# Last token tile's third-layer activations transposed on TensorE through PSUM instead of by DMA, with the tail reordered

A Trainium2 kernel in raw Bass, reviewed for correctness before it was run.

## The reference

~~~python
import numpy as np
import jax
import jax.numpy as jnp
def _softmax(x, axis=-1):
    return jax.nn.softmax(x, axis=axis)
def _gelu(x):
    return jax.nn.gelu(x, approximate=True)
def _silu(x):
    return jax.nn.silu(x)
def _sigmoid(x):
    return jax.nn.sigmoid(x)
def _layernorm(x, axis=-1, eps=1e-05):
    m = jnp.mean(x, axis=axis, keepdims=True)
    v = jnp.var(x, axis=axis, keepdims=True)
    return (x - m) / jnp.sqrt(v + eps)
def _scatter_add(tgt, idx, src, axis=0):
    return tgt.at[idx].add(src)
def _segment_sum(src, seg, n):
    return jax.ops.segment_sum(src, seg, n)
kernel_name = 'mk_xattn_ffn_d1_seqx_r4_453614'
def setup_inputs(seed: int=0):
    np.random.seed(seed)
    _w = jnp.asarray
    def _rec_inputs():
        import jax
        import jax.numpy as jnp
        _rk = jax.random.key(seed)
        x = -0.000125 + 0.9999 * jax.random.normal(jax.random.fold_in(_rk, 1), (8, 512, 512), jnp.float32)
        _lenS = 512 - jax.random.randint(jax.random.fold_in(_rk, 7), (8,), 0, max(1, 512 // 4) + 1, jnp.int32)
        _lenS2 = 64 - jax.random.randint(jax.random.fold_in(_rk, 8), (8,), 0, max(1, 64 // 4) + 1, jnp.int32)
        _ctx_2048P = jax.random.normal(jax.random.fold_in(_rk, 11), (8, 16, 512), jnp.float32)
        _ctx_2048c = jax.random.dirichlet(jax.random.fold_in(_rk, 511), 0.3 * jnp.ones((16,), jnp.float32), (8, 64))
        _ctx_2048t = jnp.einsum('bsk,bkd->bsd', _ctx_2048c, _ctx_2048P)
        _ctx_2048t = _ctx_2048t * jax.lax.rsqrt(jnp.mean(jnp.square(_ctx_2048t)) + 1e-12) * 0.953939
        ctx_2048 = -0.000514642 + 1.00011 * (_ctx_2048t + 0.3 * jax.random.normal(jax.random.fold_in(_rk, 611), (8, 64, 512), jnp.float32))
        _validS = jnp.arange(512)[None, :] < _lenS[:, None]
        _validS2 = jnp.arange(64)[None, :] < _lenS2[:, None]
        _causal = jnp.tril(jnp.ones((512, 512), dtype=bool))
        mask_BxS2_bk0 = jnp.logical_not(jnp.broadcast_to(_validS2[:, :], (8, 64)))
        return (x, ctx_2048, mask_BxS2_bk0)
    x, ctx_2048, mask_BxS2_bk0 = _rec_inputs()
    def _L0_xattn_setup():
        import jax, jax.numpy as jnp
        import numpy as np
        key = jax.random.key(seed)
        k1, k2, k3 = jax.random.split(key, 3)
        B, S, D, M = (8, 512, 512, 128)
        hidden_states = jax.random.normal(k1, (B, S, D), dtype=jnp.float32)
        memory_tokens = jax.random.normal(k2, (B, M, D), dtype=jnp.float32)
        memory_mask = jax.random.randint(k3, (B, M), 0, 2).astype(jnp.bool_)
        return {'hidden_states': hidden_states, 'memory_tokens': memory_tokens, 'memory_mask': memory_mask}
    _L0_xattn_all = _L0_xattn_setup()
    _L0_xattn_in = {k: v for k, v in _L0_xattn_all.items() if k in ()}
    del _L0_xattn_all
    def _L0_ffn_setup():
        import jax, jax.numpy as jnp
        import numpy as np
        EPS = 1e-08
        def _rmsnorm(x, g):
            return g * (x * jax.lax.rsqrt(jnp.mean(x * x, axis=-1, keepdims=True) + EPS))
        def _act_quant(x):
            scale = 127.0 / jnp.clip(jnp.max(jnp.abs(x), axis=-1, keepdims=True), 0.0001, None)
            y = jnp.clip(jnp.round(x * scale), -128, 127) / scale
            return x + jax.lax.stop_gradient(y - x)
        def _ternary_quant(w):
            s = jnp.mean(jnp.abs(w))
            wq = jnp.round(jnp.tanh(w / (s + EPS))) * jnp.arctanh(s)
            return w + jax.lax.stop_gradient(wq - w)
        def _linear_bit(x, w, g):
            xq = _act_quant(_rmsnorm(x, g))
            wq = _ternary_quant(w)
            return jnp.einsum('bsd,od->bso', xq, wq)
        key = jax.random.key(seed)
        k = jax.random.split(key, 4)
        B, S, D, H = (4, 512, 512, 2048)
        std_up = float(np.sqrt(2.0 / (D + H)))
        std_dn = float(np.sqrt(2.0 / (H + D)))
        return {'x': jax.random.normal(k[0], (B, S, D), dtype=jnp.float32), 'w1': jax.random.normal(k[1], (H, D), dtype=jnp.float32) * std_up, 'g1': jnp.ones((D,), dtype=jnp.float32), 'w2': jax.random.normal(k[2], (H, D), dtype=jnp.float32) * std_up, 'g2': jnp.ones((D,), dtype=jnp.float32), 'w3': jax.random.normal(k[3], (D, H), dtype=jnp.float32) * std_dn, 'g3': jnp.ones((H,), dtype=jnp.float32)}
    _L0_ffn_all = _L0_ffn_setup()
    _L0_ffn_in = {k: v for k, v in _L0_ffn_all.items() if k in ('w1', 'g1', 'w2', 'g2', 'w3', 'g3')}
    del _L0_ffn_all
    return {'x': x, 'ctx_2048': ctx_2048, 'mask_BxS2_bk0': mask_BxS2_bk0, 'L0_ffn_w1': _L0_ffn_in['w1'], 'L0_ffn_g1': _L0_ffn_in['g1'], 'L0_ffn_w2': _L0_ffn_in['w2'], 'L0_ffn_g2': _L0_ffn_in['g2'], 'L0_ffn_w3': _L0_ffn_in['w3'], 'L0_ffn_g3': _L0_ffn_in['g3']}
def reference(x, ctx_2048, mask_BxS2_bk0, L0_ffn_w1, L0_ffn_g1, L0_ffn_w2, L0_ffn_g2, L0_ffn_w3, L0_ffn_g3):
    import jax
    import jax.numpy as jnp
    def _L0_xattn_ref(hidden_states, memory_tokens, memory_mask):
        import jax, jax.numpy as jnp
        import numpy as np
        B, S, D = hidden_states.shape
        scale = 1.0 / jnp.sqrt(jnp.asarray(D, hidden_states.dtype))
        scores = jnp.einsum('bsd,bmd->bsm', hidden_states, memory_tokens) * scale
        neg_inf = jnp.asarray(-1e+30, scores.dtype)
        scores = jnp.where(memory_mask[:, None, :], scores, neg_inf)
        attn = jax.nn.softmax(scores, axis=-1)
        readout = jnp.einsum('bsm,bmd->bsd', attn, memory_tokens)
        valid_b = jnp.any(memory_mask, axis=-1)
        out = jnp.where(valid_b[:, None, None], readout, jnp.zeros_like(readout))
        return out
    def _L0_ffn_ref(x, w1, g1, w2, g2, w3, g3):
        import jax, jax.numpy as jnp
        import numpy as np
        EPS = 1e-08
        def _rmsnorm(x, g):
            return g * (x * jax.lax.rsqrt(jnp.mean(x * x, axis=-1, keepdims=True) + EPS))
        def _act_quant(x):
            scale = 127.0 / jnp.clip(jnp.max(jnp.abs(x), axis=-1, keepdims=True), 0.0001, None)
            y = jnp.clip(jnp.round(x * scale), -128, 127) / scale
            return x + jax.lax.stop_gradient(y - x)
        def _ternary_quant(w):
            s = jnp.mean(jnp.abs(w))
            wq = jnp.round(jnp.tanh(w / (s + EPS))) * jnp.arctanh(s)
            return w + jax.lax.stop_gradient(wq - w)
        def _linear_bit(x, w, g):
            xq = _act_quant(_rmsnorm(x, g))
            wq = _ternary_quant(w)
            return jnp.einsum('bsd,od->bso', xq, wq)
        swish = jax.nn.silu(_linear_bit(x, w1, g1))
        x_v = _linear_bit(x, w2, g2)
        h = swish * x_v
        return _linear_bit(h, w3, g3)
    x = x + _L0_xattn_ref(_layernorm(x, axis=-1), ctx_2048, mask_BxS2_bk0)
    x = x + _L0_ffn_ref(_layernorm(x, axis=-1), L0_ffn_w1, L0_ffn_g1, L0_ffn_w2, L0_ffn_g2, L0_ffn_w3, L0_ffn_g3)
    return x
_drawn_inputs = setup_inputs
def setup_inputs(seed=0):
    import zlib
    import numpy as np
    out = dict(_drawn_inputs(seed))
    spreads = {'L0_ffn_g1': (1.0, 0.2), 'L0_ffn_g2': (1.0, 0.2), 'L0_ffn_g3': (1.0, 0.2)}
    factors = {}
    for name, (base, spread) in spreads.items():
        noise = np.random.default_rng([zlib.crc32(name.encode()), seed]).standard_normal(out[name].shape)
        drawn = base * np.exp(spread * noise) if base else spread * noise
        out[name] = jnp.asarray(drawn.astype(out[name].dtype))
    for name, factor in factors.items():
        out[name] = (out[name] * factor).astype(out[name].dtype)
    return out
~~~

## The kernel before

This version passed the check below.

Parts that the change does not touch are left out, as marked.

~~~python
from contextlib import ExitStack
import concourse.bass as bass
from concourse import mybir
ALU = mybir.AluOpType
ACT = mybir.ActivationFunctionType
AX_X = mybir.AxisListType.X
F32 = mybir.dt.float32
BF16 = mybir.dt.bfloat16
U8 = mybir.dt.uint8
F16 = mybir.dt.float16
P = 128
NEG = 1e30
LN_EPS = 1e-5
RMS_EPS = 1e-8
ACT_MAX_FLOOR = 1e-4
QMAX = 127.0
MAGIC = 1.5 * 2.0 ** 23
QUANTUM = 2.0 ** -24
def bit_ffn_xattn(nc, x, xT, ctx_rows, mask, maskT, w1T, w2T, w3T, g1, g2, g3, out):
    B, S, D = x.shape
    M = ctx_rows.shape[1]
    H = g3.shape[0]
    KD = D // P
    KH = H // P
    TPB = S // P
    NT = B * TPB
    NCH = 4
    CH = H // NCH
    HB = 8
    HALF = HB * P
    NHALF = H // HALF
    WC = 4
    WN = D * H // P // WC
    SPLIT = B // 2
    assert CH == 512 and KD * 2 == HB and TPB == 4 and 2 * M == P and D == 512
    with ExitStack() as ctx:
        def sb(name, shape, dt=F32):
            return ctx.enter_context(nc.sbuf_tensor(name, shape, dt))
        def ps(name, shape, dt=F32):
            return ctx.enter_context(nc.psum_tensor(name, shape, dt))
        def sem(name):
            return ctx.enter_context(nc.semaphore(name))
        X = sb("X", [P, NT * D])
        stageA = X[:, SPLIT * TPB * D:]
        stageB = sb("stageB", [P, KD * H])
        W1q = sb("W1q", [P, NCH, KD, CH], F16)
        W2q = sb("W2q", [P, NCH, KD, CH], F16)
        W3q = sb("W3q", [P, KH, D], F16)
        xTs = sb("xTs", [P, KD, TPB, P])
        g12b = sb("g12b", [P, 2, D])
# ... lines 51 to 60 left out
        mbias = sb("mbias", [P, B, M])
        maskf = junk[:, 0:2 * B * M].bitcast(F32).rearrange("p (b m) -> p b m", b=B)
        mcol = sb("mcol", [M, B])
        valid = sb("valid", [P, B])
        xstat = sb("xstat", [P, TPB, 6])
        xmv = sb("xmv", [P, TPB, 2])
        xsum = sb("xsum", [P, TPB])
        xnm = sb("xnm", [P, TPB])
        xss = sb("xss", [P, TPB])
        xve = sb("xve", [P, TPB])
        xrs = sb("xrs", [P, TPB])
        rs = sb("rs", [P, TPB])
        sm = sb("sm", [P, TPB, M])
        smax = sb("smax", [P, TPB])
        sd = sb("sd", [P, TPB, M])
        prob = sb("prob", [P, TPB, M])
        psum_p = sb("psum_p", [P, TPB])
        rinv = sb("rinv", [P, TPB])
        rval = sb("rval", [P, TPB])
        probT = sb("probT", [P, TPB // 2, P])
        mhalf = sb("mhalf", [P, TPB])
        ones = sb("ones", [P, P])
        identf = sb("identf", [P, P])
        wabs = sb("wabs", [P, 3, WC])
        wsum = sb("wsum", [P, 3])
        ws = sb("ws", [P, 3])
        wse = sb("wse", [P, 3])
        winv = sb("winv", [P, 3])
        junk_a = sb("junk_a", [P, D], BF16)
        junk_x = sb("junk_x", [P, TPB, D], BF16)
        ser = sb("ser", [P, 3])
        sqr = sb("sqr", [P, 3])
        arg = sb("arg", [P, 2, 3])
        lns = sb("lns", [P, 2, 3])
        low = sb("low", [P, 3])
        high = sb("high", [P, 3])
        wc = sb("wc", [P, 3])
        x1sum = sb("x1sum", [P, TPB])
        anm = sb("anm", [P, 1])
        avs = sb("avs", [P, 1])
        avk = sb("avk", [P, 1])
        ak = sb("ak", [P, 1])
        ga = sb("ga", [P, 2, D])
        am = sb("am", [P, 2])
        aa = [sb(f"aa{i}", [P, 2]) for i in range(2)]
        ar = sb("ar", [P, 2])
        af = sb("af", [P, 2])
        NZ = 4
        asc = [sb(f"asc{i}", [P, 2]) for i in range(NZ)]
        asq = [sb(f"asq{i}", [P, 1]) for i in range(NZ)]
        c12 = sb("c12", [P, 2 * D], F16)
        q12T = [sb(f"q12T{i}", [P, HB, P], F16) for i in range(2)]
        sg = [sb(f"sg{i}", [P, CH]) for i in range(2)]
        hp, gh0, gh1 = (stageB[:, i * H:(i + 1) * H] for i in range(3))
        gh = (gh0, gh1)
        q3T = stageB[:, 3 * H:3 * H + H // 2].bitcast(F16).rearrange("p (k q) -> p k q", q=P)
        c3 = stageB[:, 3 * H + H // 2:4 * H].bitcast(F16)
        hss = sb("hss", [P, NHALF])
        hm = sb("hm", [P, NCH])
        hs1 = sb("hs1", [P, 1])
        hm1 = sb("hm1", [P, 1])
        hve = sb("hve", [P, 1])
        hk = sb("hk", [P, 1])
        hkk = sb("hkk", [P, 1])
        ha = [sb(f"ha{i}", [P, 1]) for i in range(2)]
        hr = sb("hr", [P, 1])
        hf = sb("hf", [P, 1])
        hsc = sb("hsc", [P, 1])
        S1 = [ps(f"S1_{i}", [P, CH]) for i in range(2)]
        S2 = [ps(f"S2_{i}", [P, CH]) for i in range(2)]
        DN = ps("DN", [P, D])
        R = [ps(f"R{i}", [P, D]) for i in range(2)]
        CT = ps("CT", [P, KD * M])
        s_const_ones = sem("const_ones")
        s_const_mhalf = sem("const_mhalf")
        s_ident_zero = sem("ident_zero")
        s_ident_f = sem("ident_f")
        s_mask_in = sem("mask_in")
        s_mask_f = sem("mask_f")
        s_mask_ready = sem("mask_ready")
        s_valid_ready = sem("valid_ready")
        s_gain3_in = sem("gain3_in")
        s_gains_in = sem("gains_in")
        s_ctxc_in = sem("ctxc_in")
        s_ctxr_in = sem("ctxr_in")
        s_xT_in = sem("xT_in")
        s_x_in = sem("x_in")
        s_w1_abs = sem("w1_abs")
        s_w2_abs = sem("w2_abs")
        s_w3_abs = sem("w3_abs")
        s_w_tot = sem("w_tot")
        s_w_totred = sem("w_totred")
        s_w_mean = sem("w_mean")
        s_w_eps = sem("w_eps")
        s_w_inv = sem("w_inv")
        s_w1_tanh = sem("w1_tanh")
        s_w2_tanh = sem("w2_tanh")
        s_w3_tanh = sem("w3_tanh")
        s_w1_q = sem("w1_q")
        s_w2_q = sem("w2_q")
        s_w3_q = sem("w3_q")
# ... lines 162 to 197 left out
        s_a_f = sem("a_f")
        s_a_sc = sem("a_sc")
        s_a_sq = sem("a_sq")
        s_c12_made = sem("c12_made")
        s_q12_in = sem("q12_in")
        s_up1_ps = sem("up1_ps")
        s_up2_ps = sem("up2_ps")
        s_silu_made = sem("silu_made")
        s_hp_made = sem("hp_made")
        s_sq_made = sem("sq_made")
        s_gh_made = sem("gh_made")
        s_gh_max = sem("gh_max")
        s_h_sum = sem("h_sum")
        s_h_max = sem("h_max")
        s_h_ve = sem("h_ve")
        s_h_k = sem("h_k")
        s_h_kk = sem("h_kk")
        s_h_a = sem("h_a")
        s_h_r = sem("h_r")
        s_h_f = sem("h_f")
        s_h_sc = sem("h_sc")
        s_c3_made = sem("c3_made")
        s_q3_in = [sem(f"q3_in_{h}") for h in range(NHALF)]
        s_down_ps = sem("down_ps")
        s_x2_made = sem("x2_made")
        s_stored = sem("stored")
        w_in = [[sem(f"w{i + 1}_in_{k}") for k in range(WC)] for i in range(3)]
        def xtile(t):
            return X[:, bass.ds(t * D, D)]
        W1f = W1q[:, :, :, :].rearrange("p c k n -> p (c k n)")
        W2f = W2q[:, :, :, :].rearrange("p c k n -> p (c k n)")
        W3f = W3q[:, :, :].rearrange("p k n -> p (k n)")
        block = ctx.enter_context(nc.Block())
        def batches(eng, slot):
            def four(b, **kw):
                for j in range(TPB):
                    slot(b, j, **kw)
            four(0, first=True, attn=True, prep=True)
            with eng.Fori(1, B - 2) as b:
                four(b, attn=True, prep=True)
            four(B - 2, attn=True)
            four(B - 1, last=True)
        def later(t, n=1):
            return not (isinstance(t, int) and t < n)
        @block.sync
        def _(sp):
            def load_ctxc(a):
# ... lines 245 to 274 left out
            def transpose_3(t, h):
                sp.wait_ge(s_c3_made, NHALF * t + h + 1)
                sp.nop(nofuse=True)
                if later(t):
                    sp.wait_ge(s_down_ps, t)
                sp.nop(nofuse=True)
                sp.dma_start_transpose(q3T[:, h * HB:(h + 1) * HB, :], c3[:, h * HALF:(h + 1) * HALF])\
                    .then_inc(s_q3_in[h], 16)
            def store(b, j, t):
# ... lines 284 to 309 left out
            load_x(1)
            def slot(b, j, first=False, last=False, attn=False, prep=False):
                t = b * TPB + j
                if not (last and j == TPB - 1):
                    transpose_12(t + 1, (j + 1) % 2)
                if first and j == 0:
                    load_w3(2)
                    load_w3(3)
                    load_x(2)
                else:
                    for h in range(NHALF):
                        transpose_3(t - 1, h)
                if first and j == 2:
                    sp.wait_ge(s_w3_q, WC)
                if not (first and j < 2):
                    if j < 2:
                        store(b - 1, j + TPB - 2, t - 2)
                    else:
                        store(b, j - 2, t - 2)
                if prep and j == 0:
                    load_ctxc(b + 2)
                    if not first:
                        load_x(b + 2)
                if prep and j == 1:
                    load_xT(b + 2)
                if prep and j == 3:
                    load_ctxr(b + 2)
            batches(sp, slot)
            for h in range(NHALF):
                transpose_3(NT - 1, h)
            for j in range(TPB - 2, TPB):
                store(B - 1, j, NT - TPB + j)
            sp.wait_ge(s_stored, 16 * NT)
        @block.gpsimd
        def _(pool):
            nc.gpsimd.memset(identf[:, :], 0.0).then_inc(s_ident_zero, 1)
            nc.gpsimd.memset(mhalf[:, :], -0.5).then_inc(s_const_mhalf, 1)
            pool.wait_ge(s_ident_zero, 1)
            nc.gpsimd.affine_select(out=identf[:, :], in_=identf[:, :], compare_op=ALU.not_equal, fill=1.0, base=0,
                                    pattern=[[-1, P]], channel_multiplier=1).then_inc(s_ident_f, 1)
            pool.wait_ge(s_const_mhalf, 1)
            def attention_mean(a):
                pool.wait_ge(s_x_sum, TPB * (a - 1))
                if later(a, 3):
                    pool.wait_ge(s_x_ss, TPB * (a - 2))
                pool.nop(nofuse=True)
                nc.gpsimd.tensor_scalar(xnm[:, :], xsum[:, :], -1.0 / D, 0.0, ALU.mult, ALU.add).then_inc(s_x_nm, 1)
            def attention(a):
                if later(a, 2):
                    pool.wait_ge(s_x_ss, TPB * (a - 1))
                    var, scale = xss[:, :], 1.0 / D
                else:
                    pool.wait_ge(s_x_mv, a + 1)
# ... lines 363 to 404 left out
            def gain_3(t, n, q):
                pool.wait_ge(s_hp_made, NCH * t + n + 1)
                if later(t, 2):
                    pool.wait_ge(s_c3_made, NHALF * (t - 2) + n * NHALF // NCH + 1)
                elif later(t) and n == 0:
                    pool.wait_ge(s_w2_q, 3)
                part = slice(n * CH, (n + 1) * CH)
                nc.gpsimd.tensor_tensor(gh[q][:, part], hp[:, part], g3b[:, part], ALU.mult).then_inc(s_gh_made, 1)
            def stage_h_root(t, z):
                pool.wait_ge(s_sq_made, NHALF * (t + 1))
                nc.gpsimd.tensor_tensor(hs1[:, :], hss[:, 0:1], hss[:, 1:2], ALU.add).then_inc(s_h_sum, 1)
                pool.wait_ge(s_h_sum, t + 1)
# ... lines 417 to 462 left out
            pool.wait_ge(s_gain3_in, 16)
            def slot(b, j, first=False, last=False, attn=False, prep=False):
                t = b * TPB + j
                ahead = not (last and j >= TPB - 2)
                old = not (first and j == 0)
                if first and j == 1:
                    arctanh_args(2)
                if old:
                    gain_3(t - 1, 3, (j - 1) % 2)
                    stage_h_root(t - 1, (j - 1) % NZ)
                elif first:
                    pool.wait_ge(s_w2_q, 2)
                if ahead:
                    stage_a_mean(t + 2, (j + 2) % TPB)
                if not (last and j == TPB - 1):
                    quantize_12(t + 1)
                    stage_a_worth(t + 1, (j + 1) % NZ)
# ... lines 480 to 482 left out
                gain_3(t, 1, j % 2)
                if attn and j == 0 and not first:
                    attention(b + 1)
                gain_3(t, 2, j % 2)
# ... lines 487 to 493 left out
            batches(pool, slot)
            gain_3(NT - 1, 3, (NT - 1) % 2)
            stage_h_root(NT - 1, (NT - 1) % NZ)
        @block.scalar
        def _(act):
            def attention_ccT(a):
                act.wait_ge(s_ccT_ps, a + 1)
                if later(a):
                    act.wait_ge(s_scores_ps, a)
                nc.scalar.copy(ccT[:, :, :].rearrange("p k m -> p (k m)"), CT[:, :]).then_inc(s_ccT_made, 1)
            def attention_exp(a):
                act.wait_ge(s_rs_made, a + 1)
                act.wait_ge(s_sd_made, a + 1)
                if later(a):
                    act.wait_ge(s_probT_ps, a)
                for j in range(TPB):
                    nc.scalar.activation(prob[:, j, :], sd[:, j, :], ACT.Exp, scale=rs[:, j:j + 1],
                                         accum_out=psum_p[:, j:j + 1]).then_inc(s_prob_made, 1)
            def attention_probT(a):
                act.wait_ge(s_probT_ps, a + 1)
                nc.scalar.copy(probT[:, :, :].rearrange("p i q -> p (i q)"), R[0][:, 0:TPB // 2 * P])\
                    .then_inc(s_probT_made, 1)
            def x_sum(a, j):
                if j == 0:
                    act.wait_ge(s_x_in, 16 * (a + 1))
                    if later(a, 3):
                        act.wait_ge(s_x_ve, a)
                    act.nop(nofuse=True)
                nc.scalar.activation(junk_x[:, j, :], xtile(a * TPB + j), ACT.Copy, accum_out=xsum[:, j:j + 1])\
                    .then_inc(s_x_sum, 1)
            def x_square(a, j):
                if j == 0:
                    act.wait_ge(s_x_nm, a - 1)
                    act.nop(nofuse=True)
                nc.scalar.activation(junk_x[:, j, :], xtile(a * TPB + j), ACT.Square, bias=xnm[:, j:j + 1],
                                     accum_out=xss[:, j:j + 1]).then_inc(s_x_ss, 1)
# ... lines 530 to 532 left out
            def stage_a_var(t):
                act.wait_ge(s_a_nm, t + 1)
                if later(t):
                    act.wait_ge(s_a_vk, t)
                nc.scalar.activation(junk_a[:, :], xtile(t), ACT.Square, bias=anm[:, :], accum_out=avs[:, :])\
                    .then_inc(s_a_vs, 1)
            def quantize_3(t, h, q):
                if later(t):
                    act.wait_ge(s_q3_in[h], 16 * t)
                elif h == 0:
                    act.wait_ge(s_w2_q, WC)
                act.wait_ge(s_h_f, t + 1)
                part = slice(h * HALF, (h + 1) * HALF)
                nc.scalar.activation(c3[:, part], gh[q][:, part], ACT.Copy, scale=hf[:, :]).then_inc(s_c3_made, 1)
            def silu(t, n, z):
                if n == 0:
                    act.wait_ge(s_a_sc, t + 1)
                if later(t) or n >= 2:
                    act.wait_ge(s_hp_made, NCH * t + n - 1)
                act.wait_ge(s_up1_ps, NCH * t + n + 1)
                nc.scalar.activation(sg[n % 2][:, :], S1[n % 2][:, :], ACT.Silu, scale=asc[z][:, 0:1])\
                    .then_inc(s_silu_made, 1)
            def square(t, h):
                act.wait_ge(s_hp_made, NCH * t + (h + 1) * NCH // NHALF)
                if later(t):
                    act.wait_ge(s_h_sum, t)
                nc.scalar.activation(junk[:, h * HALF:(h + 1) * HALF], hp[:, h * HALF:(h + 1) * HALF], ACT.Square,
                                     accum_out=hss[:, h:h + 1]).then_inc(s_sq_made, 1)
            def weight_abs(i, src, k, done):
                act.wait_ge(w_in[i][k], 16)
                unused = (W1f, W2f, W3f)[i]
                nc.scalar.activation(unused[:, k * WN:(k + 1) * WN], src[:, k * WN:(k + 1) * WN], ACT.Abs,
                                     accum_out=wabs[:, i, k:k + 1]).then_inc(done, 1)
            def weight_tanh(i, src, k, done):
                act.wait_ge(s_w_inv, i + 1)
                chunk = src[:, k * WN:(k + 1) * WN]
                nc.scalar.activation(chunk, chunk, ACT.Tanh, scale=winv[:, i:i + 1]).then_inc(done, 1)
            def logs(c0, c1, n):
                act.wait_ge(s_coef_arg, 2 * c1)
                nc.scalar.activation(lns[:, :, c0:c1], arg[:, :, c0:c1], ACT.Ln).then_inc(s_coef_ln, 1)
            attention_ccT(0)
# ... lines 574 to 586 left out
            weight_tanh(1, stageB[:, :], 1, s_w2_tanh)
            stage_a_var(1)
            logs(0, 2, 1)
            def slot(b, j, first=False, last=False, attn=False, prep=False):
                t = b * TPB + j
                old = not (first and j == 0)
                silu(t, 0, j % NZ)
                if old:
                    square(t - 1, 1)
                if attn and j == 0:
                    attention_ccT(b + 1)
                if first and j == 1:
                    logs(2, 3, 2)
                if attn and j == 1:
                    attention_exp(b + 1)
                if first and j == 1:
                    weight_tanh(2, stageA, 0, s_w3_tanh)
                if not old:
                    weight_tanh(1, stageB[:, :], 2, s_w2_tanh)
                if prep and j >= 2:
                    two(x_sum if j == 2 else x_square, b + 2, 0)
                if not (last and j >= TPB - 2):
                    stage_a_var(t + 2)
                silu(t, 1, j % NZ)
                if attn and j == 1:
                    attention_probT(b + 1)
                if not old:
                    weight_tanh(1, stageB[:, :], 3, s_w2_tanh)
                    weight_abs(2, stageA, 1, s_w3_abs)
                if prep and j == 2:
                    two(x_sum, b + 2, 2)
                if attn and j == 0 and not first:
                    two(x_square, b + 1, 2)
                busy = attn and j in (0, 2)
                if not busy:
                    silu(t, 2, j % NZ)
                if old:
                    for h in range(NHALF):
                        quantize_3(t - 1, h, (j - 1) % 2)
                if busy:
                    silu(t, 2, j % NZ)
                silu(t, 3, j % NZ)
                square(t, 0)
                if not old:
                    for k in range(2, WC):
                        weight_abs(2, stageA, k, s_w3_abs)
                if first and j == 1:
                    weight_tanh(2, stageA, 1, s_w3_tanh)
                if first and j == 1:
                    for k in range(2, WC):
                        weight_tanh(2, stageA, k, s_w3_tanh)
            batches(act, slot)
            square(NT - 1, 1)
            for h in range(NHALF):
                quantize_3(NT - 1, h, (NT - 1) % 2)
        @block.vector
        def _(dve):
            def attention_cc(a):
                dve.wait_ge(s_ctxc_in, 16 * (a + 1))
                nc.vector.bn_stats(cstat[:, :], ctxc[:, :]).then_inc(s_cc_stat, 1)
                dve.wait_ge(s_cc_stat, a + 1)
                dve.nop(nofuse=True)
                nc.vector.bn_aggr(cmean[:, :], cstat[:, :]).then_inc(s_cc_mean, 1)
                dve.wait_ge(s_cc_mean, a + 1)
                if later(a):
                    dve.wait_ge(s_ccT_ps, a)
                nc.vector.tensor_scalar(cc[:, :], ctxc[:, :], cmean[:, 0:1], mcol[:, bass.ds(a, 1)],
                                        ALU.subtract, ALU.mult).then_inc(s_cc_made, 1)
            def attention_xstat(a):
                dve.wait_ge(s_x_in, 16 * (a + 1))
                if later(a):
                    dve.wait_ge(s_x_mv, a)
                for j in range(TPB):
                    nc.vector.bn_stats(xstat[:, j, :], xtile(a * TPB + j)).then_inc(s_x_stat, 1)
                dve.wait_ge(s_x_stat, TPB * (a + 1))
                if later(a):
                    dve.wait_ge(s_x_ve, a)
                dve.nop(nofuse=True)
                for j in range(TPB):
# ... lines 666 to 720 left out
            def gate(t, n):
                dve.wait_ge(s_silu_made, NCH * t + n + 1)
                dve.wait_ge(s_up2_ps, NCH * t + n + 1)
                if later(t):
                    dve.wait_ge(s_sq_made, NHALF * (t - 1) + n * NHALF // NCH + 1)
                nc.vector.tensor_tensor(hp[:, n * CH:(n + 1) * CH], sg[n % 2][:, :], S2[n % 2][:, :], ALU.mult)\
                    .then_inc(s_hp_made, 1)
            def max_3(t, n, q):
                dve.wait_ge(s_gh_made, NCH * t + n + 1)
                nc.vector.tensor_reduce(hm[:, n:n + 1], gh[q][:, n * CH:(n + 1) * CH], AX_X, ALU.max,
                                        apply_absolute_value=True).then_inc(s_gh_max, 1)
            def stage_h_factor(t, z, q):
# ... lines 733 to 742 left out
                if later(t):
                    dve.wait_ge(s_c3_made, NHALF * t)
                nc.vector.tensor_scalar(hf[:, :], hr[:, :], hkk[:, :], QMAX * QUANTUM, ALU.mult, ALU.mult)\
                    .then_inc(s_h_f, 1)
            def worth_3(t, q):
                if later(t):
                    dve.wait_ge(s_x2_made, t)
                nc.vector.tensor_scalar(hsc[:, :], ha[q][:, :], wc[:, 2:3], None, ALU.mult).then_inc(s_h_sc, 1)
            def result(t):
                dve.wait_ge(s_down_ps, t + 1)
                dve.wait_ge(s_h_sc, t + 1)
                xt = xtile(t)
                nc.vector.scalar_tensor_tensor(out=xt, in0=DN[:, :], scalar=hsc[:, :], in1=xt, op0=ALU.mult,
                                               op1=ALU.add).then_inc(s_x2_made, 1)
            def weight_abs(i, src, k, done):
                dve.wait_ge(w_in[i][k], 16)
                nc.vector.tensor_reduce(wabs[:, i, k:k + 1], src[:, k * WN:(k + 1) * WN], AX_X, ALU.add,
                                        apply_absolute_value=True).then_inc(done, 1)
            def weight_mean(i):
                n = i + 1
                dve.wait_ge(s_w_tot, n)
                nc.vector.tensor_reduce(wsum[:, i:n], DN[:, 0:WC], AX_X, ALU.add).then_inc(s_w_totred, 1)
                dve.wait_ge(s_w_totred, n)
                nc.vector.tensor_scalar(ws[:, i:n], wsum[:, i:n], 1.0 / (D * H), None, ALU.mult).then_inc(s_w_mean, 1)
                nc.vector.tensor_scalar(wse[:, i:n], wsum[:, i:n], 1.0 / (D * H), RMS_EPS, ALU.mult, ALU.add).then_inc(s_w_eps, 1)
                dve.wait_ge(s_w_eps, n)
                nc.vector.reciprocal(winv[:, i:n], wse[:, i:n]).then_inc(s_w_inv, 1)
            def weight_round(src, dst, k, done_tanh, done):
                dve.wait_ge(done_tanh, k + 1)
                nc.vector.tensor_scalar(dst[:, k * WN:(k + 1) * WN], src[:, k * WN:(k + 1) * WN], MAGIC, MAGIC,
                                        ALU.add, ALU.subtract).then_inc(done, 1)
            nc.vector.memset(ones[:, :], 1.0).then_inc(s_const_ones, 1)
            dve.wait_ge(s_mask_in, 32)
            nc.vector.tensor_copy(mcol[:, :], mask8T[:, :]).then_inc(s_mask_ready, 1)
            nc.vector.tensor_scalar(mbias[:, :, :].rearrange("p b m -> p (b m)"), mask8[:, :], NEG, -NEG,
                                    ALU.mult, ALU.add).then_inc(s_mask_ready, 1)
            nc.vector.tensor_copy(maskf[:, :, :].rearrange("p b m -> p (b m)"), mask8[:, :]).then_inc(s_mask_f, 1)
            dve.wait_ge(s_mask_ready, 2)
            attention_cc(0)
            dve.wait_ge(s_mask_f, 1)
            nc.vector.tensor_reduce(valid[:, :], maskf[:, :, :], AX_X, ALU.max).then_inc(s_valid_ready, 1)
            dve.wait_ge(s_valid_ready, 1)
            attention_xstat(0)
            attention_softmax(0)
            attention_norm(0)
            weight_abs(0, stageA, 3, s_w1_abs)
            weight_mean(0)
            weight_abs(1, stageB[:, :], 0, s_w2_abs)
            attention_x1(0, 0)
            weight_round(stageA, W1f, 0, s_w1_tanh, s_w1_q)
            weight_abs(1, stageB[:, :], 1, s_w2_abs)
            dve.wait_ge(s_gains_in, 32)
            stage_a_gain(0)
            stage_a_max(0)
            stage_a_factor(0, 0)
            weight_round(stageA, W1f, 1, s_w1_tanh, s_w1_q)
# ... lines 799 to 807 left out
            stage_a_factor(1, 1)
            def slot(b, j, first=False, last=False, attn=False, prep=False):
                t = b * TPB + j
                ahead = not (last and j >= TPB - 2)
                if first and j == 1:
                    weight_mean(2)
                gate(t, 0)
                if not (first and j == 0):
                    max_3(t - 1, 3, (j - 1) % 2)
                    stage_h_factor(t - 1, (j - 1) % NZ, (j - 1) % 2)
# ... lines 818 to 821 left out
                if first and j == 0:
                    weight_abs(2, stageA, 0, s_w3_abs)
                    weight_round(stageB[:, :], W2f, 3, s_w2_tanh, s_w2_q)
                old = not (first and j < 2)
                if old and j == 1:
                    worth_3(t - 2, j % 2)
                    result(t - 2)
                gate(t, 1)
                if old and j != 1:
                    worth_3(t - 2, j % 2)
                    result(t - 2)
                if attn and j < 3:
                    stage_a_max(t + 2)
                gate(t, 2)
                if ahead and not (attn and j < 3):
                    stage_a_max(t + 2)
                max_3(t, 0, j % 2)
# ... lines 839 to 843 left out
                if attn and j == 0:
                    attention_softmax(b + 1)
                max_3(t, 1, j % 2)
                if ahead:
                    stage_a_factor(t + 2, j % 2)
                if attn and j == 1:
                    attention_norm(b + 1)
                if prep and j == 2:
                    attention_cc(b + 2)
                if attn and j == 3:
                    attention_x1(b + 1, 1)
                if first and j == 1:
                    weight_round(stageA, W3f, 1, s_w3_tanh, s_w3_q)
                max_3(t, 2, j % 2)
                if attn and j == 1:
                    attention_x1(b + 1, 0)
                if first and j == 1:
                    for k in range(2, WC):
                        weight_round(stageA, W3f, k, s_w3_tanh, s_w3_q)
                    dve.wait_ge(s_coef_ready, 2)
            batches(dve, slot)
            max_3(NT - 1, 3, (NT - 1) % 2)
            stage_h_factor(NT - 1, (NT - 1) % NZ, (NT - 1) % 2)
            for t in range(NT - 2, NT):
                worth_3(t, t % 2)
                result(t)
        @block.tensor
        def _(pe):
            pe.wait_ge(s_ident_f, 1)
            pe.wait_ge(s_const_ones, 1)
            def attention_ccT(a):
                pe.wait_ge(s_cc_made, a + 1)
                if later(a):
                    pe.wait_ge(s_ccT_made, a)
                pe.nop(nofuse=True)
                for k in range(KD):
                    mm = nc.tensor.transpose(CT[:, k * M:(k + 1) * M], cc[:, k * P:(k + 1) * P], identf[0:M, 0:M])
                mm.then_inc(s_ccT_ps, 1)
            def attention_scores(a):
                pe.wait_ge(s_ccT_made, a + 1)
                if later(a):
                    pe.wait_ge(s_x1_made, TPB * a)
                pe.wait_ge(s_xT_in, 16 * (a + 1))
                for j in range(TPB):
                    for k in range(KD):
                        mm = nc.tensor.matmul(R[1][:, j * M:(j + 1) * M], xTs[:, k, j, :], ccT[:, k, :],
                                              start=(k == 0), stop=(k == KD - 1))
                mm.then_inc(s_scores_ps, 1)
            def attention_probT(a):
                pe.wait_ge(s_prob_made, TPB * (a + 1))
                for i in range(TPB // 2):
                    mm = nc.tensor.transpose(R[0][:, i * P:(i + 1) * P],
                                             prob[:, 2 * i:2 * i + 2, :].rearrange("p j m -> p (j m)"), identf[:, :])
                mm.then_inc(s_probT_ps, 1)
            def attention_readout(a, i):
                if i == 0:
                    pe.wait_ge(s_probT_made, a + 1)
                    pe.wait_ge(s_ctxr_in, 32 * (a + 1))
                else:
                    pe.wait_ge(s_x1_made, TPB * a + 2)
                for e in range(2):
                    mm = nc.tensor.matmul(R[e][:, :], probT[e * M:(e + 1) * M, i, :], ctxr[e * M:(e + 1) * M, :],
                                          start=True, stop=True)
                mm.then_inc(s_ro_ps, 1)
            def weight_total(i, done):
                pe.wait_ge(done, WC)
                if i > 0:
                    pe.wait_ge(s_w_totred, i)
                nc.tensor.matmul(DN[:, 0:WC], ones[:, :], wabs[:, i, :], start=True, stop=True).then_inc(s_w_tot, 1)
            def up(t, n, q):
                if n == 0:
                    pe.wait_ge(s_q12_in, 16 * (t + 1))
                for i, (bank, w, wq, done, used) in enumerate(((S1, W1q, s_w1_q, s_up1_ps, s_silu_made),
                                                               (S2, W2q, s_w2_q, s_up2_ps, s_hp_made))):
                    if later(t) or n >= 2:
                        pe.wait_ge(used, NCH * t + n - 1)
                    if not later(t):
                        pe.wait_ge(wq, n + 1)
                    for k in range(KD):
                        mm = nc.tensor.matmul(bank[n % 2][:, :], q12T[q][:, i * KD + k, :], w[:, n, k, :],
                                              start=(k == 0), stop=(k == KD - 1))
                    mm.then_inc(done, 1)
            def down(t):
                if later(t):
                    pe.wait_ge(s_x2_made, t)
                for k in range(KH):
                    if k % HB == 0:
                        pe.wait_ge(s_q3_in[k // HB], 16 * (t + 1))
                    if not later(t) and k % (KH // WC) == 0:
                        pe.wait_ge(s_w3_q, k // (KH // WC) + 1)
                    mm = nc.tensor.matmul(DN[:, :], q3T[:, k, :], W3q[:, k, :], start=(k == 0), stop=(k == KH - 1))
                mm.then_inc(s_down_ps, 1)
            attention_ccT(0)
            attention_scores(0)
            attention_probT(0)
            weight_total(0, s_w1_abs)
            for i in range(2):
                attention_readout(0, i)
            weight_total(1, s_w2_abs)
            def slot(b, j, first=False, last=False, attn=False, prep=False):
                t = b * TPB + j
                q = j % 2
                a = b + 1
                up(t, 0, q)
                if attn and j == 0:
                    attention_ccT(a)
                if first and j == 1:
                    weight_total(2, s_w3_abs)
                if not (first and j < 2):
                    down(t - 2)
                up(t, 1, q)
                if attn and j == 0:
                    attention_scores(a)
                if attn and j == 1:
                    attention_probT(a)
                if attn and j == 2:
                    attention_readout(a, 1)
                up(t, 2, q)
                up(t, 3, q)
                if attn and j == 1:
                    attention_readout(a, 0)
                if first and j == 1:
                    pe.wait_ge(s_w_totred, 3)
            batches(pe, slot)
            down(NT - 2)
            down(NT - 1)
def kernel(**inputs):
    import numpy as np
    import concourse.bacc as bacc
    from concourse.bass_utils import run_bass_kernel_spmd
    P_ = 128
    x = np.asarray(inputs["x"])
    Bn, Sn, Dn = x.shape
    Tn = Sn // P_
    mask = np.asarray(inputs["mask_BxS2_bk0"])
    def blocks(w, chunks):
        K, N = w.shape
        w = w.reshape(K // P_, P_, chunks, N // chunks).transpose(1, 2, 0, 3)
        return np.ascontiguousarray(w).reshape(P_, K // P_ * N)
    arrays = {
        "x": np.ascontiguousarray(x),
        "xT": np.ascontiguousarray(x.reshape(Bn, P_, Tn, Dn // P_, P_).transpose(0, 4, 3, 2, 1)).reshape(Bn, P_, Dn // P_ * Sn),
        "ctx": np.ascontiguousarray(inputs["ctx_2048"]),
        "mask": np.ascontiguousarray(mask).reshape(-1),
        "maskT": np.ascontiguousarray(mask.T),
        "w1T": blocks(np.asarray(inputs["L0_ffn_w1"]).T, 4),
        "w2T": blocks(np.asarray(inputs["L0_ffn_w2"]).T, 4),
        "w3T": blocks(np.asarray(inputs["L0_ffn_w3"]).T, 1),
        "g1": np.ascontiguousarray(inputs["L0_ffn_g1"]),
        "g2": np.ascontiguousarray(inputs["L0_ffn_g2"]),
        "g3": np.ascontiguousarray(inputs["L0_ffn_g3"]),
    }
    nc = bacc.Bacc("TRN2", target_bir_lowering=False, num_devices=1)
    args = [nc.dram_tensor(f"in_{n}", a.shape, mybir.dt.from_np(a.dtype), kind="ExternalInput").ap()
            for n, a in arrays.items()]
    out = nc.dram_tensor("out_x2", (Bn, Sn, Dn), F32, kind="ExternalOutput").ap()
# ... lines 1000 to 1003 left out
~~~

## The change

For the final tile nothing is left to hide the latency of the two DMA transposes that turn `c3` into `q3T`. TensorE now transposes `c3` in fp16 into the two `S1` banks, which are idle by then. VectorE copies three quarters of the result into `q3T` and ScalarE the fourth. The quantization of tile 30 is also moved earlier on ScalarE in the last slot, so its DMA transpose starts sooner, and `down` for the last tile starts quarter by quarter.

~~~diff
--- before.py
+++ after.py
@@ -80,8 +80,9 @@
         probT = sb("probT", [P, TPB // 2, P])
         mhalf = sb("mhalf", [P, TPB])
         ones = sb("ones", [P, P])
         identf = sb("identf", [P, P])
+        ident16 = sb("ident16", [P, P], F16)
         wabs = sb("wabs", [P, 3, WC])
         wsum = sb("wsum", [P, 3])
         ws = sb("ws", [P, 3])
         wse = sb("wse", [P, 3])
@@ -130,12 +131,14 @@
         S2 = [ps(f"S2_{i}", [P, CH]) for i in range(2)]
         DN = ps("DN", [P, D])
         R = [ps(f"R{i}", [P, D]) for i in range(2)]
         CT = ps("CT", [P, KD * M])
+        q3P = [S1[h][:, :].bitcast(F16) for h in range(2)]
         s_const_ones = sem("const_ones")
         s_const_mhalf = sem("const_mhalf")
         s_ident_zero = sem("ident_zero")
         s_ident_f = sem("ident_f")
+        s_ident_h = sem("ident_h")
         s_mask_in = sem("mask_in")
         s_mask_f = sem("mask_f")
         s_mask_ready = sem("mask_ready")
         s_valid_ready = sem("valid_ready")
@@ -217,8 +220,11 @@
         s_h_f = sem("h_f")
         s_h_sc = sem("h_sc")
         s_c3_made = sem("c3_made")
         s_q3_in = [sem(f"q3_in_{h}") for h in range(NHALF)]
+        s_q3_ps = sem("q3_ps")
+        s_q3_dve = sem("q3_dve")
+        s_q3_act = sem("q3_act")
         s_down_ps = sem("down_ps")
         s_x2_made = sem("x2_made")
         s_stored = sem("stored")
         w_in = [[sem(f"w{i + 1}_in_{k}") for k in range(WC)] for i in range(3)]
@@ -334,10 +340,8 @@
                     load_xT(b + 2)
                 if prep and j == 3:
                     load_ctxr(b + 2)
             batches(sp, slot)
-            for h in range(NHALF):
-                transpose_3(NT - 1, h)
             for j in range(TPB - 2, TPB):
                 store(B - 1, j, NT - TPB + j)
             sp.wait_ge(s_stored, 16 * NT)
         @block.gpsimd
@@ -606,8 +610,12 @@
                 if prep and j >= 2:
                     two(x_sum if j == 2 else x_square, b + 2, 0)
                 if not (last and j >= TPB - 2):
                     stage_a_var(t + 2)
+                closing = last and j == TPB - 1
+                if closing:
+                    for h in range(NHALF):
+                        quantize_3(t - 1, h, (j - 1) % 2)
                 silu(t, 1, j % NZ)
                 if attn and j == 1:
                     attention_probT(b + 1)
                 if not old:
@@ -619,9 +627,9 @@
                     two(x_square, b + 1, 2)
                 busy = attn and j in (0, 2)
                 if not busy:
                     silu(t, 2, j % NZ)
-                if old:
+                if old and not closing:
                     for h in range(NHALF):
                         quantize_3(t - 1, h, (j - 1) % 2)
                 if busy:
                     silu(t, 2, j % NZ)
@@ -638,8 +646,10 @@
             batches(act, slot)
             square(NT - 1, 1)
             for h in range(NHALF):
                 quantize_3(NT - 1, h, (NT - 1) % 2)
+            act.wait_ge(s_q3_ps, 2)
+            nc.scalar.copy(q3T[:, 3 * HB // 2:, :].rearrange("p k q -> p (k q)"), q3P[1][:, CH:]).then_inc(s_q3_act, 1)
         @block.vector
         def _(dve):
             def attention_cc(a):
                 dve.wait_ge(s_ctxc_in, 16 * (a + 1))
@@ -771,8 +781,10 @@
                 dve.wait_ge(done_tanh, k + 1)
                 nc.vector.tensor_scalar(dst[:, k * WN:(k + 1) * WN], src[:, k * WN:(k + 1) * WN], MAGIC, MAGIC,
                                         ALU.add, ALU.subtract).then_inc(done, 1)
             nc.vector.memset(ones[:, :], 1.0).then_inc(s_const_ones, 1)
+            dve.wait_ge(s_ident_f, 1)
+            nc.vector.tensor_copy(ident16[:, :], identf[:, :]).then_inc(s_ident_h, 1)
             dve.wait_ge(s_mask_in, 32)
             nc.vector.tensor_copy(mcol[:, :], mask8T[:, :]).then_inc(s_mask_ready, 1)
             nc.vector.tensor_scalar(mbias[:, :, :].rearrange("p b m -> p (b m)"), mask8[:, :], NEG, -NEG,
                                     ALU.mult, ALU.add).then_inc(s_mask_ready, 1)
@@ -863,11 +875,17 @@
                     dve.wait_ge(s_coef_ready, 2)
             batches(dve, slot)
             max_3(NT - 1, 3, (NT - 1) % 2)
             stage_h_factor(NT - 1, (NT - 1) % NZ, (NT - 1) % 2)
-            for t in range(NT - 2, NT):
-                worth_3(t, t % 2)
-                result(t)
+            worth_3(NT - 2, NT % 2)
+            result(NT - 2)
+            for i in range(3):
+                if i % 2 == 0:
+                    dve.wait_ge(s_q3_ps, i // 2 + 1)
+                nc.vector.tensor_copy(q3T[:, i * HB // 2:(i + 1) * HB // 2, :].rearrange("p k q -> p (k q)"),
+                                      q3P[i // 2][:, i % 2 * CH:(i % 2 + 1) * CH]).then_inc(s_q3_dve, 1)
+            worth_3(NT - 1, (NT - 1) % 2)
+            result(NT - 1)
         @block.tensor
         def _(pe):
             pe.wait_ge(s_ident_f, 1)
             pe.wait_ge(s_const_ones, 1)
@@ -922,13 +940,26 @@
                     for k in range(KD):
                         mm = nc.tensor.matmul(bank[n % 2][:, :], q12T[q][:, i * KD + k, :], w[:, n, k, :],
                                               start=(k == 0), stop=(k == KD - 1))
                     mm.then_inc(done, 1)
-            def down(t):
+            def turn_3(t):
+                pe.wait_ge(s_ident_h, 1)
+                for h in range(NHALF):
+                    pe.wait_ge(s_c3_made, NHALF * t + h + 1)
+                    for k in range(HB):
+                        mm = nc.tensor.transpose(q3P[h][:, k * P:(k + 1) * P], c3[:, (h * HB + k) * P:(h * HB + k + 1) * P],
+                                                 ident16[:, :])
+                    mm.then_inc(s_q3_ps, 1)
+            def down(t, turned=False):
                 if later(t):
                     pe.wait_ge(s_x2_made, t)
                 for k in range(KH):
-                    if k % HB == 0:
+                    if turned:
+                        if k == 3 * HB // 2:
+                            pe.wait_ge(s_q3_act, 1)
+                        elif k % (HB // 2) == 0:
+                            pe.wait_ge(s_q3_dve, k // (HB // 2) + 1)
+                    elif k % HB == 0:
                         pe.wait_ge(s_q3_in[k // HB], 16 * (t + 1))
                     if not later(t) and k % (KH // WC) == 0:
                         pe.wait_ge(s_w3_q, k // (KH // WC) + 1)
                     mm = nc.tensor.matmul(DN[:, :], q3T[:, k, :], W3q[:, k, :], start=(k == 0), stop=(k == KH - 1))
@@ -965,9 +996,10 @@
                 if first and j == 1:
                     pe.wait_ge(s_w_totred, 3)
             batches(pe, slot)
             down(NT - 2)
-            down(NT - 1)
+            turn_3(NT - 1)
+            down(NT - 1, True)
 def kernel(**inputs):
     import numpy as np
     import concourse.bacc as bacc
     from concourse.bass_utils import run_bass_kernel_spmd
~~~

## The check

The check is the build for the chip, then a run in the instruction-level simulator with its race detector on. The run must end, and the outputs must be finite and agree with the reference within bounds. The ways it can end:

A. it passes
B. a data race: two accesses to the same memory (SBUF, PSUM or DRAM) that nothing orders, a PSUM bank conflict among them
C. a semaphore race: a wait that different increments can meet, or an increment or clear that is not ordered with a wait and can change what the wait sees
D. deadlock or hang: instructions wait on each other for ever, whether the build finds the cycle, the simulator stops, or the run times out
E. NaN or inf turns up in an output or on the way
F. wrong values: finite, but they differ from the reference by more than the check allows
G. a read of memory that was never written or still holds another tile's data, or an access out of bounds
H. the build refuses the kernel: no space, an operand or instruction that the hardware rules do not allow, or a check of the builder such as low-precision accumulation
I. the chip stops the program with an error

## The review, before the run

Constants: NT = 32, NHALF = 2, HB = 8, KH = 16, CH = 512. The last tile is t = 31.

**Layout.** `q3P[h]` is one 2 KiB bank seen as 1024 fp16, which is eight blocks of 128. Block `h*HB+k` goes to columns `k*P`.
- VectorE copies i = 0, 1, 2 fill `q3T` blocks 0-3, 4-7 and 8-11 from bank 0 low, bank 0 high and bank 1 low.
- ScalarE fills blocks 12-15 from `q3P[1][:, CH:]`. All 16 blocks are covered once.
- `out[p, q] = c3[q, k*128+p]` matches the K order of `W3q`.

**Dtypes and numerics.** Input, identity and output of the transpose are all fp16. `c3` holds small integers times 2^-24, which are fp16 subnormals. The matmul in `down` already reads such values and `quantize_3` already writes them, and fp32 holds them exactly. Both copies should preserve them.

**`S1` reuse.** Before `turn_3` writes, `silu(31, 3)` must have read its bank. The chain is `s_silu_made`, `gate`, `s_hp_made`, `gain_3`, `s_gh_made`, `max_3`, `s_h_f`, `quantize_3`, then `s_c3_made` 63 and 64 on TensorE. Safe.

**`c3`.** `quantize_3(31, h)` waits `s_q3_in[h]` for 496. SP still issues transposes 0 to 30, which gives 31·16 = 496. Safe.

**`q3T` write after read.** VectorE copies follow `result(30)`, which waits `s_down_ps` 31. ScalarE waits `s_q3_ps` 2, raised by TensorE after `down(30)` in program order, and matmuls complete in order. Safe.

**Counts.**
- `s_q3_ps` reaches 2, `s_q3_dve` reaches 3 and `s_q3_act` reaches 1.
- `down(31, True)` waits `s_q3_dve` 1, 2, 3 at k = 0, 4, 8 and `s_q3_act` at k = 12.
- It also waits `s_x2_made` 31, from `result(30)`, before overwriting `DN`.

**Deadlock.** The `closing` move puts `quantize_3(30)` before `silu(31, 1)`. It needs `s_h_f` 31, hence `gate(31, 0)`, `gain_3(30, 3)` and `square(30, 1)`. These need only `silu(31, 0)` and older work. TensorE, VectorE and ScalarE tails show no cycle. The new `dve.wait_ge(s_ident_f, 1)` depends only on the opening GpSimd work.

**Space.** `ident16` adds 256 bytes per partition. A rough sum comes to about 203 KiB, before allocation padding, of about 208 KiB. It should fit.

**Least trusted place: bank `S1[1]` after `s_q3_ps` reaches 2.** Two engines are released by the same value. VectorE at i = 2 does `dve.wait_ge(s_q3_ps, i // 2 + 1)`, which is 2, and reads `q3P[1][:, 0:512]`. ScalarE does `act.wait_ge(s_q3_ps, 2)` and reads `q3P[1][:, CH:]`.

The halves are disjoint in bytes, but both lie in one 2 KiB bank and cover all four quadrants. `s_q3_dve` is waited only by TensorE, and so is `s_q3_act`. Nothing orders the two reads.

The Trainium skill's PSUM page says two engines on one bank and quadrant collide even when both only read and the columns are disjoint. It reports wrong data as well as an error, and no arbitration.

The overlap is realistic. The ScalarE copy takes about 0.57 µs from `s_q3_ps` 2. VectorE reaches i = 2 after two copies from bank 0 and starts around the same time.

The visible older code avoids this sharing: ScalarE reads `S1` and `CT`, VectorE reads `S2` and `DN`, and turns on `R` go through semaphores. VectorE reading `S1[0]` while TensorE fills `S1[1]` is fine, because those are different banks.

The open question is whether the race detector counts a read against a read as a bank conflict. If it only looks for a write in the pair, the change passes. Giving each engine a whole bank, or having ScalarE wait `s_q3_dve` 3, would remove the doubt.

Chances: A 0.41, B 0.49, C 0.01, D 0.02, E 0.01, F 0.02, G 0.01, H 0.02, I 0.01.

Forecast: B

## The result

The version failed with a data race.

~~~text
PsumBankConflict: PSUM bank conflict (core 0): Activation READ(S1_1) and the earlier DVE READ(S1_1) both use PSUM bank 1, partitions 0-31, and nothing orders them: the earlier instruction is DVE instruction #883 and engine Activation is only synchronized with DVE instructions through #878. Two engines may not access one 2048-byte PSUM bank within the same 32-partition quadrant at the same time, reads included and whether or not their bytes overlap (here partitions 0-127 on DVE and 0-127 on Activation): the bank is one single-ported RAM per partition and the hardware does not arbitrate. On trn2 the NEFF runs to completion and NRT reports TRAINIUM_NC_ERROR_TYPE_PSUM_COLLISION (NRT_EXEC_COMPLETED_WITH_ERR, code 1004), a colliding read can return corrupted data and a colliding Activation or DVE write is mostly dropped; measured for every pairing of a PE write, an Activation read or write and a DVE read or write in one block, clean across quadrants and across banks. Order the two with a semaphore wait, or put them on different banks. (neuron-cc's scheduler fences such pairs, in a pass concourse does not run; Tile serializes the accesses to each PSUM bank.)
Prior Instruction I-3446 : DVE TensorCopy wait:S[q3_ps]>=2 out=[dt.float16@stageB_set+13312:[[16384, 128], [1, 512]]] in=[dt.float16@S1_1_set:[[1024, 128], [1, 512]]]  update:S[q3_dve]++1
Current Instruction I-2142 : ACT TensorCopy wait:S[q3_ps]>=2 out=[dt.float16@stageB_set+13824:[[16384, 128], [1, 512]]] in=[dt.float16@S1_1_set+512:[[1024, 128], [1, 512]]]  update:S[q3_act]++1
~~~

## The repair

A later version passed the same check. Against the failing version:

~~~diff
--- before.py
+++ after.py
@@ -126,19 +126,19 @@
         ha = [sb(f"ha{i}", [P, 1]) for i in range(2)]
         hr = sb("hr", [P, 1])
         hf = sb("hf", [P, 1])
         hsc = sb("hsc", [P, 1])
         S1 = [ps(f"S1_{i}", [P, CH]) for i in range(2)]
         S2 = [ps(f"S2_{i}", [P, CH]) for i in range(2)]
         DN = ps("DN", [P, D])
         R = [ps(f"R{i}", [P, D]) for i in range(2)]
         CT = ps("CT", [P, KD * M])
-        q3P = [S1[h][:, :].bitcast(F16) for h in range(2)]
+        q3P = [bank[:, :].bitcast(F16) for bank in (S1[0], S1[1], S2[0])]
         s_const_ones = sem("const_ones")
         s_const_mhalf = sem("const_mhalf")
         s_ident_zero = sem("ident_zero")
         s_ident_f = sem("ident_f")
         s_ident_h = sem("ident_h")
         s_mask_in = sem("mask_in")
         s_mask_f = sem("mask_f")
         s_mask_ready = sem("mask_ready")
         s_valid_ready = sem("valid_ready")
@@ -641,20 +641,20 @@
                 if first and j == 1:
                     weight_tanh(2, stageA, 1, s_w3_tanh)
                 if first and j == 1:
                     for k in range(2, WC):
                         weight_tanh(2, stageA, k, s_w3_tanh)
             batches(act, slot)
             square(NT - 1, 1)
             for h in range(NHALF):
                 quantize_3(NT - 1, h, (NT - 1) % 2)
-            act.wait_ge(s_q3_ps, 2)
-            nc.scalar.copy(q3T[:, 3 * HB // 2:, :].rearrange("p k q -> p (k q)"), q3P[1][:, CH:]).then_inc(s_q3_act, 1)
+            act.wait_ge(s_q3_ps, 3)
+            nc.scalar.copy(q3T[:, 3 * HB // 2:, :].rearrange("p k q -> p (k q)"), q3P[2][:, 0:CH]).then_inc(s_q3_act, 1)
         @block.vector
         def _(dve):
             def attention_cc(a):
                 dve.wait_ge(s_ctxc_in, 16 * (a + 1))
                 nc.vector.bn_stats(cstat[:, :], ctxc[:, :]).then_inc(s_cc_stat, 1)
                 dve.wait_ge(s_cc_stat, a + 1)
                 dve.nop(nofuse=True)
                 nc.vector.bn_aggr(cmean[:, :], cstat[:, :]).then_inc(s_cc_mean, 1)
                 dve.wait_ge(s_cc_mean, a + 1)
@@ -939,22 +939,24 @@
                         pe.wait_ge(wq, n + 1)
                     for k in range(KD):
                         mm = nc.tensor.matmul(bank[n % 2][:, :], q12T[q][:, i * KD + k, :], w[:, n, k, :],
                                               start=(k == 0), stop=(k == KD - 1))
                     mm.then_inc(done, 1)
             def turn_3(t):
                 pe.wait_ge(s_ident_h, 1)
                 for h in range(NHALF):
                     pe.wait_ge(s_c3_made, NHALF * t + h + 1)
-                    for k in range(HB):
-                        mm = nc.tensor.transpose(q3P[h][:, k * P:(k + 1) * P], c3[:, (h * HB + k) * P:(h * HB + k + 1) * P],
+                    for k in range(h * HB, (h + 1) * HB):
+                        bank, place = (2, k - 3 * HB // 2) if k >= 3 * HB // 2 else (h, k - h * HB)
+                        mm = nc.tensor.transpose(q3P[bank][:, place * P:(place + 1) * P], c3[:, k * P:(k + 1) * P],
                                                  ident16[:, :])
-                    mm.then_inc(s_q3_ps, 1)
+                        if k in (HB - 1, 3 * HB // 2 - 1, KH - 1):
+                            mm.then_inc(s_q3_ps, 1)
             def down(t, turned=False):
                 if later(t):
                     pe.wait_ge(s_x2_made, t)
                 for k in range(KH):
                     if turned:
                         if k == 3 * HB // 2:
                             pe.wait_ge(s_q3_act, 1)
                         elif k % (HB // 2) == 0:
                             pe.wait_ge(s_q3_dve, k // (HB // 2) + 1)
~~~

## Which parts matter

Each of these was run through the same check:

- only the part of the repair at lines 135 to 135 (from `q3P = [S1[h][:, :].bitcast(F16) for h in range(2)]`) of the failing version: failed with a data race, as before
- only the part of the repair at lines 650 to 651 (from `act.wait_ge(s_q3_ps, 2)`) of the failing version: was refused by the build ("IndexError: list index out of range /   line 1032, in kernel: bit_ffn_xattn(nc, *args, out) /   line 501, in bit_ffn_xattn: @block.scalar")
- only the part of the repair at lines 948 to 951 (from `for k in range(HB):`) of the failing version: was refused by the build ("IndexError: list index out of range /   line 1034, in kernel: bit_ffn_xattn(nc, *args, out) /   line 888, in bit_ffn_xattn: @block.tensor")
- the repair without its part at lines 135 to 135 (from `q3P = [S1[h][:, :].bitcast(F16) for h in range(2)]`) of the failing version: was refused by the build ("IndexError: list index out of range /   line 1034, in kernel: bit_ffn_xattn(nc, *args, out) /   line 501, in bit_ffn_xattn: @block.scalar")
- the repair without its part at lines 650 to 651 (from `act.wait_ge(s_q3_ps, 2)`) of the failing version: failed with a data race, as before
- the repair without its part at lines 948 to 951 (from `for k in range(HB):`) of the failing version: deadlocked ("DeadlockException: Deadlock detected! / simulate(): machine quiescent with 14 timeline(s) still parked — deadlock: /   core 0 I-2142: parked on SemWait { wait: SyncWait { sync_type: semaphore, id: 189, ant_name: Some("q3_ps"), wait_mode: sem_ge_imm, wait_value: Some(3), wait_reg: None }, receive_overhead_ns: 8 }")

## Why

**The fault.** `q3P = [S1[h][:, :].bitcast(F16) for h in range(2)]` spreads the sixteen transposed blocks over two PSUM banks, eight per bank. The evacuation is split three quarters to one quarter, so the second bank, `S1[1]`, has two readers.

- VectorE, trip i = 2 of the closing loop: `dve.wait_ge(s_q3_ps, i // 2 + 1)` waits for 2. It then copies `q3P[1][:, 0:512]` into blocks 8 to 11 of `q3T`.
- ScalarE: `act.wait_ge(s_q3_ps, 2)`, then `q3P[1][:, CH:]` goes into blocks 12 to 15.

The message names these two. `q3T` begins at fp16 element 3·2048·2 = 12288 of `stageB`. Block 8 is therefore at 12288 + 8·128 = 13312 and block 12 at 13824, the two output offsets printed. The inputs are `S1_1` at 0 and at +512.

Both instructions are released by the same value of the same semaphore, raised by TensorE. `s_q3_dve` and `s_q3_act` are waited only in `down`, on TensorE. The common wait orders each reader after the transposes and says nothing about the other reader.

The tool says ScalarE is synchronized with VectorE through #878, and the conflicting copy is #883. Counting back from trip i = 2 gives two earlier copies (882, 881), `result(NT - 2)` (880), `worth_3(NT - 2, ...)` (879) and the `hf` write of `stage_h_factor` (878). That write is what `act.wait_ge(s_h_f, t + 1)` in `quantize_3` waits for. It is ScalarE's last ordering with VectorE.

The byte ranges are disjoint, but the rule is per bank and 32-partition quadrant, reads included. Both copies cover all 128 partitions of one bank.

**The repair.** It has three parts, and they work only together.

- `q3P` gains a third bank, `S2[0]`.
- `turn_3` sends blocks 12 to 15 there and raises `s_q3_ps` after k = 7, 11 and 15, three times in all.
- ScalarE waits for 3 and reads `q3P[2][:, 0:CH]`.

In these closing copies VectorE now reads only `S1[0]` and `S1[1]`, and ScalarE only `S2[0]`. While VectorE reads `S1[1]` after value 2, the last four transposes go to `S2[0]`, another bank. This is a cure: the shared bank is gone.

**What the part runs show.**

- The bank list alone fails as before, because nothing uses the third entry.
- Either of the other two parts alone fails to build, as `q3P[2]` does not exist.
- The repair without the ScalarE part races as before. ScalarE still reads `S1[1]`.
- The repair without the `turn_3` part deadlocks. The unchanged `turn_3` raises `s_q3_ps` only twice in the whole kernel, while ScalarE is parked on `wait_value: Some(3)`.

The rest of the change stays untouched in the passing version: `ident16`, the `closing` order on ScalarE, the removed SP transposes and the waits in `down`. None of it caused the failure.

**Not settled.** The two ScalarE lines were never tried apart. Keeping two banks and making ScalarE wait `s_q3_dve` for 3 before its copy would also order the pair, at the price of running the copies one after another (not run).

## On a chip

Yes, if the two copies overlap in time: the Trainium skill's page "PSUM — Partial Sum Buffer" reports that a ScalarE read and a VectorE read of one bank and quadrant raise `PSUM_COLLISION` (status 1004) even at disjoint columns, and that colliding reads mostly return wrong data. The tool message names the same error and says that a colliding read can return corrupted data; here wrong data would enter `q3T` and so the last tile's output. No chip run of this kernel is shown, so how often the copies would overlap is unknown.

## The review in hindsight

The forecast was right, and the review named the exact pair. The deciding step was to see that "Two engines are released by the same value", and then to check that `s_q3_dve` and `s_q3_act` are waited only by TensorE, which leaves no edge between the readers.

The remaining hesitation was "whether the race detector counts a read against a read as a bank conflict", which kept A at 0.41. The PSUM rule the review had just cited already includes reads, and the check's list names a PSUM bank conflict among the data races. That supported more weight on B.

The timing estimate, "starts around the same time", was not needed for the forecast: the message is about missing order, not measured overlap.

Of the two remedies offered, separating the engines by bank is the direction the passing version took. The other, a wait on `s_q3_dve` 3, was not run. The space, count and deadlock checks on the untouched parts agree with the repaired version passing.

## What to carry to other kernels

When the emptying of a PSUM result is split between two engines, check that no two engines, TensorE's writes included, use one bank and 32-partition quadrant without a semaphore wait that orders them; disjoint columns of one bank are not enough, even for two reads. Two waits on the same producer value order each reader after the producer, not against each other. When part of the result moves to a new bank, change the bank list, the writer's signals and the reader's wait together: the partial repairs here failed to build, raced again or deadlocked.
